# A change to a kernel

A Trainium2 kernel in Tile for eight cores. Each change is traced through the code before it is run; then its result is given, and at the end why.

## The inputs

From the reference program:

~~~python
kernel_name = 'mk_seq_postln_d1_jaxref_r4_2717a1'
~~~

The reference program's inputs, by name, type and shape, before any split over the cores:

~~~text
L0_attn_x: bfloat16 [16, 1024, 256]
L0_attn_Wq: bfloat16 [256, 256]
L0_attn_bq: bfloat16 [256]
L0_attn_Wk: bfloat16 [256, 256]
L0_attn_bk: bfloat16 [256]
L0_attn_Wv: bfloat16 [256, 256]
L0_attn_bv: bfloat16 [256]
L0_attn_Wo: bfloat16 [256, 256]
L0_attn_bo: bfloat16 [256]
L0_ffn_W1: bfloat16 [1024, 256]
L0_ffn_b1: bfloat16 [1024]
L0_ffn_W2: bfloat16 [256, 1024]
L0_ffn_b2: bfloat16 [256]
~~~

## The kernel

This version passes the check below.

~~~python
import math
import numpy as np
import ml_dtypes
import concourse.bass as bass
from concourse import mybir
BF = mybir.dt.bfloat16
F32 = mybir.dt.float32
AF = mybir.ActivationFunctionType
OP = mybir.AluOpType
AX = mybir.AxisListType
PSUM = bass.MemoryType.PSUM
B, S, D, H, HD, DFF = 2, 1024, 256, 16, 16, 1024
EPS_LN = 1e-5
EPS_Q = 1e-5
ALPHA = 1.5
VW = 32
RATE = 0.78
LIM = 100
def input_shard_spec():
    return {"L0_attn_x": (("core_a", "core_b", "hbm"), None, None)}
def _tables():
    inv = 1.0 / 10000.0 ** (np.arange(0, HD, 2, dtype=np.float32) / HD)
    fr = np.outer(np.arange(S, dtype=np.float32), inv.astype(np.float32))
    cos, sin = np.cos(fr), np.sin(fr)
    j = (np.arange(128) % HD) // 2
    sign = np.where(np.arange(128) % 2 == 0, -1.0, 1.0)
    ct = cos[:, j].T.astype(np.float32)
    st = (sin[:, j].T * sign[:, None]).astype(np.float32)
    tab = np.stack([ct.reshape(128, 2, 512), st.reshape(128, 2, 512)], axis=2)
    return np.ascontiguousarray(tab.reshape(128, 2048))
def _selectors():
    p = np.arange(128)
    r = p % 32
    sel = np.zeros((128, 8 + 128), np.float32)
    for par in range(2):
        own = (r // 16) == par
        slot = r == (16 if par == 0 else 0)
        sel[:, par * 4 + 0] = own
        sel[:, par * 4 + 1] = slot
        sel[:, par * 4 + 2] = ~slot
        sel[:, par * 4 + 3] = slot
        for i in range(128):
            if own[i]:
                sel[i, 8 + (i // 32) * 32 + (16 if par == 0 else 0)] = -ALPHA / 256.0
    return sel
def kernel(tc, ins, outs):
    nc = tc.nc
    x_d = ins["L0_attn_x"]
    out_d = outs[0]
    bf = ml_dtypes.bfloat16
    idm_np = np.zeros((128, 256), np.float32)
    idm_np[:, 0:128] = np.eye(128)
    idm_np[np.arange(128) ^ 1, 128 + np.arange(128)] = 1.0
    idm_d = nc.inline_tensor(idm_np.astype(bf), name="c_idm")
    tab_d = nc.inline_tensor(_tables(), name="c_tab")
    sel_d = nc.inline_tensor(_selectors(), name="c_sel")
    import contextlib
    es = contextlib.ExitStack()
    with es:
        const = es.enter_context(tc.tile_pool(name="const", bufs=1))
        big = es.enter_context(tc.tile_pool(name="big", bufs=1))
        work = es.enter_context(tc.tile_pool(name="work", bufs=2))
        ptp = es.enter_context(tc.tile_pool(name="ptp", bufs=3))
        small = es.enter_context(tc.tile_pool(name="small", bufs=4))
        ps_s = es.enter_context(tc.tile_pool(name="ps_s", bufs=1, space=PSUM))
        ps_o = es.enter_context(tc.tile_pool(name="ps_o", bufs=1, space=PSUM))
        ps_m = es.enter_context(tc.tile_pool(name="ps_m", bufs=2, space=PSUM))
        idm = const.tile([128, 2, 128], BF, name="idm")
        nc.scalar.dma_start(out=idm[:], in_=idm_d[:, :].rearrange("p (r e) -> p r e", r=2))
        ident, swap = idm[:, 0, :], idm[:, 1, :]
        wT = {nm: const.tile([128, 2, D], BF, name=f"wT_{nm}") for nm in ("q", "k", "v", "o")}
        xs = [[big.tile([128, 4, D], BF, name=f"xs{b}{n}") for n in range(2)] for b in range(B)]
        xT = [[big.tile([128, 2, 512], BF, name=f"xT{b}{n}") for n in range(2)] for b in range(B)]
        w1T = const.tile([128, 2, DFF], BF, name="w1T")
        w2T = const.tile([128, 8, D], BF, name="w2T")
        ffw = work.tile([128, 4, 2048], BF, name="ev", bufs=1)
        def load_w(nm):
            nc.sync.dma_start_transpose(out=wT[nm][:], in_=ins[f"L0_attn_W{nm}"][:, :])
        def load_x(b, n):
            nc.sync.dma_start_transpose(out=xT[b][n][:], in_=x_d[b, n * 512:(n + 1) * 512, :])
        tab = [const.tile([128, 2, 512], F32, name=f"tab{n}") for n in range(2)]
        bcol = const.tile([128, 3, 2], BF, name="bcol")
        sel = const.tile([128, 8 + 128], F32, name="sel")
        tab_v = tab_d[:, :].rearrange("p (n r s) -> p n r s", n=2, r=2)
        load_x(0, 0)
        load_w("k")
        load_w("q")
        nc.scalar.dma_start(out=sel[:], in_=sel_d[:, :])
        for hf in range(2):
            nc.scalar.dma_start(out=tab[0][:, :, hf * 256:(hf + 1) * 256], in_=tab_v[:, 0, :, hf * 256:(hf + 1) * 256])
        for i, nm in ((0, "q"), (1, "k")):
            nc.gpsimd.dma_start(out=bcol[:, i, :], in_=ins[f"L0_attn_b{nm}"][:].rearrange("(m p) -> p m", p=128))
        load_w("v")
        load_x(0, 1)
        nc.sync.dma_start(out=tab[1][:], in_=tab_v[:, 1])
        load_w("o")
        nc.sync.dma_start_transpose(out=ffw[:, 0, :].rearrange("p (c f) -> p c f", c=2), in_=ins["L0_ffn_W1"][:, :])
        nc.sync.dma_start_transpose(out=ffw[:, 1, :].rearrange("p (f d) -> p f d", f=8), in_=ins["L0_ffn_W2"][:, :])
        for n in range(2):
            load_x(1, n)
        for b in range(B):
            for n in range(2):
                nc.sync.dma_start(out=xs[b][n][:], in_=x_d[b, n * 512:(n + 1) * 512, :].rearrange("(t p) d -> p t d", p=128))
        zeros = work.tile([128, 512], BF, name="rope0")
        nc.vector.memset(zeros[:], 0.0)
        warm = const.tile([128, 1], F32, name="warm")
        nc.vector.memset(warm[:], 0.0)
        nc.scalar.preload_act_table_set("natural_log_exp_and_others")
        nc.scalar.activation(out=warm[:], in_=warm[:], func=AF.Exp)
        epsln = const.tile([128, 1], F32, name="epsln")
        nc.vector.memset(epsln[:], EPS_LN)
        ones_row = const.tile([1, 128], BF, name="ones_row")
        nc.gpsimd.memset(ones_row[:], 1.0)
        ones_sq = const.tile([128, 128], F32, name="ones_sq")
        nc.gpsimd.memset(ones_sq[:], 1.0)
        mhalf = const.tile([128, 2], F32, name="mhalf")
        nc.gpsimd.memset(mhalf[:], -0.5)
        V, kT, qT = [], [], []
        for b in range(B):
            v_ = [big.tile([128, 2, H, VW], BF, name=f"V{b}{t}") for t in range(4)]
            for t in v_:
                nc.gpsimd.memset(t[:, :, :, HD + 1:VW], 0.0)
                nc.gpsimd.memset(t[:, :, :, HD:HD + 1], 1.0)
            V.append(v_)
            kT.append([[big.tile([128, 512], BF, name=f"kT{b}{g}{n}") for n in range(2)] for g in range(4)])
            qT.append([[big.tile([128, 512], BF, name=f"qT{b}{g}{n}") for n in range(2)] for g in range(4)])
        nc.gpsimd.dma_start(out=bcol[:, 2, :], in_=ins["L0_attn_bv"][:].rearrange("(m p) -> p m", p=128))
        b1c = const.tile([128, 8], BF, name="b1c")
        nc.gpsimd.dma_start(out=b1c[:], in_=ins["L0_ffn_b1"][:].rearrange("(m p) -> p m", p=128))
        rows = const.tile([1, 2, D], BF, name="rows")
        nc.gpsimd.dma_start(out=rows[:, 0, :], in_=ins["L0_attn_bo"][:].rearrange("(o d) -> o d", o=1))
        nc.gpsimd.dma_start(out=rows[:, 1, :], in_=ins["L0_ffn_b2"][:].rearrange("(o d) -> o d", o=1))
        def msb():
            return ps_m.tile([128, 512], F32, name="ms")
        def msbf(shape):
            return ps_m.tile(shape, BF, name="ms")
        def scratch(dt=F32):
            k = turn[0] = (turn[0] + 1) % 4
            if k % 2:
                return ps_m.tile([128, 512 if dt is F32 else 1024], dt, name="ms")[:, 0:512]
            return ps_s.tile([128, 3 - k // 2, 512 if dt is F32 else 1024], dt, name=f"sc{k // 2}")[:, 0, 0:512]
        def scratch_sc(dt):
            turn[0] = 1 if turn[0] in (0, 3) else 3
            return scratch(dt)
        turn = [3]
        def heat(n, src=None):
            ps = ps_o.tile([128, 512], F32, name="acc")
            for _ in range(n):
                nc.tensor.matmul(ps[:], zeros[:, 0:128] if src is None else ident, zeros[:] if src is None else src, start=True, stop=True)
        bias2 = const.tile([128, 2, 2, 2], F32, name="bias2")
        def prep_bias():
            ps = msb()
            for r in range(2):
                nc.tensor.matmul(ps[:, r * 4:r * 4 + 4], idm[:, r, :], bcol[:, 0:2, :].rearrange("p i m -> p (i m)"), start=True, stop=True)
            nc.vector.tensor_copy(out=bias2[:].rearrange("p i r m -> p r i m"), in_=ps[:, 0:8].rearrange("p (r i m) -> p r i m", r=2, i=2))
        bvb = const.tile([128, 2, 128], BF, name="bvb")
        bo_bc = const.tile([128, D], F32, name="bo_bc")
        b2_bc = const.tile([128, D], F32, name="b2_bc")
        def prep_rows():
            for c in range(2):
                nc.gpsimd.tensor_copy(out=bvb[:, c, :], in_=bcol[:, 2, c:c + 1].to_broadcast([128, 128]))
            yield -2
            ps = msb()
            for c in range(2):
                nc.tensor.matmul(ps[:, 0:D], bvb[:, c, :], wT["o"][:, c, :], start=(c == 0), stop=False)
            nc.tensor.matmul(ps[:, 0:D], ones_row[:], rows[:, 0, :], start=False, stop=True)
            nc.vector.tensor_copy(out=bo_bc[:], in_=ps[:, 0:D])
            yield 1
            ps = msb()
            nc.tensor.matmul(ps[:, 0:D], ones_row[:], rows[:, 1, :], start=True, stop=True)
            nc.vector.tensor_copy(out=b2_bc[:], in_=ps[:, 0:D])
            yield 1
        comp = {}
        def stat(nm, m, r, c):
            return (wR if r else wT)[nm][:, c, m * 128:(m + 1) * 128]
        wR = {nm: const.tile([128, 2, D], BF, name=f"wR_{nm}") for nm in ("q", "k")}
        def prep_rot(nm, m, copy):
            dst, src = [t[:].rearrange("p c (m e t) -> p c m e t", m=2, t=2)[:, :, m] for t in (wR[nm], wT[nm])]
            for t in range(2):
                copy(out=dst[:, :, :, t], in_=src[:, :, :, 1 - t])
        def proj(b, nm, m, n, early=False):
            i = 0 if nm == "q" else 1
            cp = work.tile([128, 512], BF, name=f"cp_{nm}{m}{n}", bufs=1)
            comp[(b, nm, m, n)] = cp
            ab = []
            for r in range(2):
                ps = scratch() if early is True else msb()[:]
                for c in range(2):
                    nc.tensor.matmul(ps, stat(nm, m, r, c), xT[b][n][:, c, :], start=(c == 0), stop=(c == 1))
                t = work.tile([128, 512], F32, name=f"rope{r}")
                nc.vector.scalar_tensor_tensor(out=t[:], in0=ps, scalar=bias2[:, i, r, m:m + 1], in1=tab[n][:, r, :], op0=OP.add, op1=OP.mult)
                ab.append(t)
                if r == 0:
                    yield 1
            eng = nc.vector if early and nm == "q" else nc.gpsimd
            eng.tensor_tensor(out=cp[:], in0=ab[0][:], in1=ab[1][:], op=OP.add)
            yield 1
        def k_split(b, m, par, n, eng=None):
            (eng or nc.gpsimd).tensor_scalar(out=kT[b][m * 2 + par][n][:], in0=comp[(b, "k", m, n)][:], scalar1=sel[:, par * 4:par * 4 + 1], scalar2=sel[:, par * 4 + 1:par * 4 + 2], op0=OP.mult, op1=OP.add)
        wsel = {}
        def wsel_piece(b, m, early=False):
            ks = small.tile([128, 1], F32, name="ks")
            if early:
                junk = work.tile([128, 256], BF, name="aq1", bufs=1)
                nc.scalar.activation(out=junk[:], in_=comp[(b, "k", m, 0)][:, 0:256], func=AF.Abs, accum_out=ks[:])
            else:
                nc.vector.tensor_reduce(out=ks[:], in_=comp[(b, "k", m, 0)][:, 0:256], axis=AX.X, op=OP.add, apply_absolute_value=True)
            w = work.tile([128, 128], BF, name=f"wsel{m}", bufs=1)
            nc.vector.tensor_scalar(out=w[:], in0=sel[:, 8:136], scalar1=ks[:], scalar2=None, op0=OP.mult)
            wsel[(b, m)] = w
        absq = {}
        def abs_piece(b, m, n, early=False):
            aq = work.tile([128, 512], BF, name=f"aq{n}", bufs=1)
            cq = comp[(b, "q", m, n)]
            if early:
                nc.scalar.activation(out=aq[:], in_=cq[:], func=AF.Abs)
            else:
                nc.vector.tensor_scalar(out=aq[:].bitcast(mybir.dt.int16), in0=cq[:].bitcast(mybir.dt.int16), scalar1=0x7FFF, scalar2=None, op0=OP.bitwise_and)
            absq[(b, m, n)] = aq
        def q_split(b, m, n, pars=(0, 1)):
            ps = msb()[:]
            nc.tensor.matmul(ps, wsel[(b, m)][:], absq[(b, m, n)][:], start=True, stop=True)
            for par in pars:
                nc.vector.scalar_tensor_tensor(out=qT[b][m * 2 + par][n][:], in0=ps, scalar=sel[:, par * 4 + 3:par * 4 + 4], in1=comp[(b, "q", m, n)][:], op0=OP.mult, op1=OP.add)
        def v_piece(b, t2):
            ps = msb()
            for u in range(2):
                t = t2 * 2 + u
                for c in range(2):
                    nc.tensor.matmul(ps[:, u * D:(u + 1) * D], xT[b][t // 4][:, c, (t % 4) * 128:(t % 4 + 1) * 128], wT["v"][:, c, :], start=(c == 0), stop=(c == 1))
            nc.vector.tensor_copy(out=V[b][t2][:, :, :, 0:HD], in_=ps[:].rearrange("p (u h d) -> p u h d", u=2, d=HD))
        def quant(src, n, nm):
            s = small.tile([128, 2], F32, name="gs")
            flat = ffw[:, src, :]
            for hf in range(2):
                nc.vector.tensor_reduce(out=s[:, hf:hf + 1], in_=flat[:, hf * 1024:(hf + 1) * 1024], axis=AX.X, op=OP.add, apply_absolute_value=True)
                yield -1 - 2 * hf
            ps = msb()
            nc.tensor.matmul(ps[:, 0:2], ones_sq[:], s[:], start=True, stop=True)
            th = const.tile([128, 4], F32, name=f"th_{nm}")
            nc.vector.tensor_reduce(out=th[:, 2:3], in_=ps[:, 0:2], axis=AX.X, op=OP.add)
            nc.vector.tensor_scalar(out=th[:, 0:1], in0=th[:, 2:3], scalar1=0.5 / n, scalar2=0.5 * EPS_Q, op0=OP.mult, op1=OP.add)
            nc.vector.tensor_scalar(out=th[:, 1:2], in0=th[:, 0:1], scalar1=-1.0, scalar2=None, op0=OP.mult)
            yield -1
            neg = ffw[:, 2, :]
            qf = w2T[:].rearrange("p f d -> p (f d)") if src else w1T[:].rearrange("p c f -> p (c f)")
            nc.vector.tensor_scalar(out=neg, in0=flat, scalar1=th[:, 1:2], scalar2=None, op0=OP.is_lt)
            yield -1
            nc.vector.tensor_scalar(out=qf, in0=flat, scalar1=th[:, 0:1], scalar2=None, op0=OP.is_gt)
            yield -1
            nc.gpsimd.tensor_tensor(out=qf, in0=qf, in1=neg, op=OP.subtract)
            yield -1
        def late_prep():
            yield from prep_rows()
            yield from quant(0, 1024.0 * 256.0, "w1")
            yield from quant(1, 1024.0 * 256.0, "w2")
        chunks = [(0, 0, 512), (0, 512, 512), (1, 0, 256), (1, 256, 256), (1, 512, 128), (1, 640, 128), (1, 768, 128), (1, 896, 128)]
        steps, ends = [], []
        flow = []
        for ci, (b, q0, nq) in enumerate(chunks):
            flow += [(ci, g, kc, j) for g in range(4) for kc in range(8 * nq // 512) for j in range(4)]
            ends.append(len(flow))
        while sum(map(len, steps)) < len(flow):
            at = sum(map(len, steps))
            steps.append(flow[at:at + (2 if len(steps) % 2 else 3)])
        nsteps = len(steps)
        ends = [next(i for i in range(nsteps) if sum(map(len, steps[:i + 1])) >= e) for e in ends]
        rden = const.tile([128, B * S // 128 * H], F32, name="rden")
        rbase = [sum(c[2] for c in chunks[:ci]) // 128 * H for ci in range(len(chunks))]
        o_t, pts, acc = {}, {}, {}
        def scores(i, us=None):
            us = steps[i] if us is None else us
            ps = ps_s.tile([128, 3 - i % 2, 512], F32, name=f"sc{i % 2}")
            for kk in range(4):
                for a, (ci, g, kc, j) in enumerate(us):
                    b, q0, nq = chunks[ci]
                    kpu = 512 // nq
                    if kk >= kpu:
                        continue
                    kt = kc * kpu + kk
                    r = slice(32 * j, 32 * j + 32)
                    nc.tensor.matmul(
                        ps[:, a, kk * nq:(kk + 1) * nq], kT[b][g][kt // 4][r, (kt % 4) * 128:(kt % 4 + 1) * 128],
                        qT[b][g][q0 // 512][r, q0 % 512:q0 % 512 + nq], start=True, stop=True)
            pt = ptp.tile([128, 3 - i % 2, 512], BF, name=f"pt{i % 2}")
            nc.scalar.activation(out=pt[:, 0:len(us), :], in_=ps[:, 0:len(us), :], func=AF.Exp, scale=0.25)
            for a, u in enumerate(us):
                pts[u] = pt[:, a, :]
        def pv(u):
            ci, g, kc, j = u
            b, q0, nq = chunks[ci]
            kpu, nqt = 512 // nq, nq // 128
            pt = pts.pop(u)
            if kc == 0 and j == 0:
                acc[(ci, g)] = (ps_o.tile([128, nqt, 4, VW], F32, name="acc"), [])
            a, st = acc[(ci, g)]
            h = (g // 2) * 8 + 2 * j + g % 2
            for kk in range(kpu):
                kt = kc * kpu + kk
                for qt in range(nqt):
                    is_st = kt == 0 and j == 0 and qt == 0
                    col = kk * nq + qt * 128
                    ins_ = nc.tensor.matmul(
                        a[:, qt, j, :], pt[:, col:col + 128], V[b][kt // 2][:, kt % 2, h, :],
                        start=is_st, stop=(kt == 7 and j == 3 and qt == nqt - 1), skip_group_check=True)
                    if is_st:
                        st.append(ins_)
                    elif kt == 0:
                        tc.add_manual_dep(ins_.ins, st[0].ins.name, mybir.DependencyInfo(mybir.DependencyClass.NoSync, mybir.DependencyReason.DATA), reason="bank start")
            if kt == 7 and j == 3:
                if g == 0:
                    o_t[ci] = work.tile([128, nqt, D], BF, name="o_t")
                r0 = rbase[ci] + g * 4 * nqt
                r = rden[:, r0:r0 + 4 * nqt].rearrange("p (a c) -> p a c", c=4)
                nc.vector.reciprocal(out=r, in_=a[:, :, :, HD])
                ov = o_t[ci][:].rearrange("p q (m j e d) -> p q m j e d", m=2, j=4, e=2)[:, :, g // 2, :, g % 2, :]
                nc.vector.tensor_tensor(out=ov, in0=a[:, :, :, 0:HD], in1=r.unsqueeze(3).to_broadcast([128, nqt, 4, HD]), op=OP.mult)
        def rstd_of(mv, n):
            r = small.tile([128, 2], F32, name="rstd", bufs=4)
            nc.gpsimd.tensor_scalar(out=r[:, 0:n], in0=mv[:, 0:n, 1], scalar1=EPS_LN, scalar2=None, op0=OP.add)
            nc.gpsimd.tensor_tensor(out=r[:, 0:n], in0=r[:, 0:n], in1=mhalf[:, 0:n], op=OP.pow)
            return r
        def tail(ci):
            b, q0, nq = chunks[ci]
            nqt = nq // 128
            lag = 1 if nq == 128 else 2
            pairs = [list(range(a, min(a + 2, nqt))) for a in range(0, nqt, 2)]
            o = o_t[ci]
            x_ = xs[b][q0 // 512]
            xb = work.tile([128, nqt, D], F32, name=f"xb{ci % 2}", bufs=1)
            for qt in range(nqt):
                nc.gpsimd.tensor_tensor(out=xb[:, qt, :], in0=x_[:, q0 % 512 // 128 + qt, :], in1=bo_bc[:], op=OP.add)
            def transposed(src, nm):
                ps = msbf([128, 2, nq])
                for qt in range(nqt):
                    for c in range(2):
                        nc.tensor.transpose(ps[:, c, qt * 128:(qt + 1) * 128], src[:, qt, c * 128:(c + 1) * 128], ident)
                t = work.tile([128, 2, nq], BF, name=nm)
                nc.vector.tensor_copy(out=t[:], in_=ps[:])
                return t
            def norm(qts, t, mv, r, dst):
                for u, qt in enumerate(qts):
                    nc.vector.tensor_scalar(out=dst[:, qt, :], in0=t[:, u, :], scalar1=mv[:, u, 0:1], scalar2=r[:, u:u + 1], op0=OP.subtract, op1=OP.mult)
            def stats(ps, res, qts):
                n = len(qts)
                t = work.tile([128, 2, D], F32, name=f"t1{ci % 2}")
                nc.vector.tensor_tensor(out=t[:, 0:n, :], in0=ps[:, 0:n * D].rearrange("p (u d) -> p u d", u=n), in1=res[:, qts[0]:qts[0] + n, :], op=OP.add)
                mv = small.tile([128, 2, 2], F32, name="mv", bufs=4)
                for u in range(n):
                    bs = small.tile([128, 6], F32, name="bs")
                    nc.vector.bn_stats(out=bs[:], in_=t[:, u, :])
                    nc.vector.bn_aggr(out=mv[:, u, :], in_=bs[:])
                return t, mv, rstd_of(mv, n)
            oT = transposed(o, "oT")
            yield lag
            x1 = work.tile([128, nqt, D], BF, name="x1")
            xr = work.tile([128, nqt, D], F32, name=f"xb{ci % 2}", bufs=1)
            pend = []
            for qts in pairs:
                ps = msb()
                for u, qt in enumerate(qts):
                    for c in range(2):
                        nc.tensor.matmul(ps[:, u * D:(u + 1) * D], oT[:, c, qt * 128:(qt + 1) * 128], wT["o"][:, c, :], start=(c == 0), stop=(c == 1))
                pend.append((qts,) + stats(ps, xb, qts))
                yield 1 + (qts is pairs[-1])
            for qts, t, mv, r in pend:
                norm(qts, t, mv, r, x1)
                for qt in qts:
                    nc.gpsimd.tensor_tensor(out=xr[:, qt, :], in0=x1[:, qt, :], in1=b2_bc[:], op=OP.add)
                yield -lag if qts is pairs[-1] else -1
            x1T = transposed(x1, "x1T")
            yield lag
            hT = work.tile([128, 8, nq], BF, name=f"hT{ci % 2}", bufs=1)
            fpb = 512 // nq
            for f0 in range(0, 8, fpb):
                ps = msb()
                for f in range(f0, f0 + fpb):
                    o_ = (f - f0) * nq
                    for c in range(2):
                        nc.tensor.matmul(ps[:, o_:o_ + nq], w1T[:, c, f * 128:(f + 1) * 128], x1T[:, c, :], start=(c == 0), stop=(c == 1))
                for f in range(f0, f0 + fpb):
                    o_ = (f - f0) * nq
                    nc.vector.tensor_scalar(out=hT[:, f, :], in0=ps[:, o_:o_ + nq], scalar1=b1c[:, f:f + 1], scalar2=0.0, op0=OP.add, op1=OP.max)
                yield 1 + f0 // (8 - fpb)
            ob = work.tile([128, nqt, D], BF, name="ob")
            pend = []
            for qts in pairs:
                ps = msb()
                n = 0
                for u, qt in enumerate(qts):
                    for f in range(8):
                        nc.tensor.matmul(ps[:, u * D:(u + 1) * D], hT[:, f, qt * 128:(qt + 1) * 128], w2T[:, f, :], start=(f == 0), stop=(f == 7))
                        n += 1
                        if n % 4 == 0 and n < 8 * len(qts):
                            yield 1
                pend.append((qts,) + stats(ps, xr, qts))
                yield 1 + (qts is pairs[-1])
            for qts, t, mv, r in pend:
                norm(qts, t, mv, r, ob)
            send(ci, ob)
            yield 1
        def last_tail(ci):
            b, q0, nq = chunks[ci]
            n, c0 = q0 // 512, q0 % 512
            ps1 = msb()[:, 0:D]
            for c in range(2):
                nc.tensor.matmul(ps1, bvb[:, c, :], wT["o"][:, c, :], start=(c == 0), stop=False, skip_group_check=True)
            nc.tensor.matmul(ps1, ones_row[:], rows[:, 0, :], start=False, stop=False, skip_group_check=True)
            for c in range(2):
                nc.tensor.matmul(ps1[:, c * 128:(c + 1) * 128], xT[b][n][:, c, c0:c0 + 128], ident, start=False, stop=False, skip_group_check=True)
            yield 0
            def transposed(src, nm):
                ps = scratch_sc(BF)
                for c in range(2):
                    nc.tensor.transpose(ps[:, c * 128:(c + 1) * 128], src[:, 0, c * 128:(c + 1) * 128], ident)
                t = work.tile([128, 2, 128], BF, name=nm)
                nc.vector.tensor_copy(out=t[:].rearrange("p c q -> p (c q)"), in_=ps[:, 0:256])
                return t
            def norm(ps, dst):
                bs = small.tile([128, 6], F32, name="bs")
                nc.vector.bn_stats(out=bs[:], in_=ps)
                mv = small.tile([128, 2], F32, name="mv", bufs=4)
                nc.vector.bn_aggr(out=mv[:], in_=bs[:])
                r = small.tile([128, 2], F32, name="rstd", bufs=4)
                nc.scalar.activation(out=r[:, 0:1], in_=mv[:, 1:2], func=AF.Ln, bias=epsln[:])
                nc.scalar.activation(out=r[:, 1:2], in_=r[:, 0:1], func=AF.Exp, scale=-0.5)
                nc.vector.tensor_scalar(out=dst, in0=ps, scalar1=mv[:, 0:1], scalar2=r[:, 1:2], op0=OP.subtract, op1=OP.mult)
            oT = transposed(o_t[ci], "oT")
            check(1, rbase[-1], B * S // 128 * H)
            yield 1
            for c in range(2):
                nc.tensor.matmul(ps1, oT[:, c, :], wT["o"][:, c, :], start=False, stop=(c == 1), skip_group_check=True)
            x1 = work.tile([128, 1, D], BF, name="x1")
            norm(ps1, x1[:, 0, :])
            yield 4
            x1T = transposed(x1, "x1T")
            yield 1
            hT = work.tile([128, 8, nq], BF, name=f"hT{ci % 2}", bufs=1)
            for k in range(4):
                ps = scratch()
                for u in range(2):
                    f = k * 2 + u
                    for c in range(2):
                        nc.tensor.matmul(ps[:, u * 128:(u + 1) * 128], w1T[:, c, f * 128:(f + 1) * 128], x1T[:, c, :], start=(c == 0), stop=(c == 1))
                for u in range(2):
                    f = k * 2 + u
                    if k % 2:
                        nc.scalar.activation(out=hT[:, f, :], in_=ps[:, u * 128:(u + 1) * 128], func=AF.Relu, bias=b1c[:, f:f + 1])
                    else:
                        nc.vector.tensor_scalar(out=hT[:, f, :], in0=ps[:, u * 128:(u + 1) * 128], scalar1=b1c[:, f:f + 1], scalar2=0.0, op0=OP.add, op1=OP.max)
            ob = work.tile([128, 1, D + 2], BF, name="ob")
            bank = ps_o.tile([128, 512], F32, name="acc")
            ps2 = bank[:, 0:D]
            nc.tensor.matmul(ps2, ones_row[:], rows[:, 1, :], start=True, stop=False, skip_group_check=True)
            for c in range(2):
                nc.tensor.matmul(ps2[:, c * 128:(c + 1) * 128], x1T[:, c, :], ident, start=False, stop=False, skip_group_check=True)
            ps = scratch()
            nc.tensor.matmul(ps[:, 0:2], ones_sq[:], okay[:], start=True, stop=True)
            nc.vector.tensor_reduce(out=okay[:, 0:1], in_=ps[:, 0:2], axis=AX.X, op=OP.add)
            nc.vector.tensor_scalar(out=ob[:, 0, D:D + 2], in0=okay[:, 0:1].to_broadcast([128, 2]), scalar1=255.5, scalar2=None, op0=OP.is_lt)
            for f in range(8):
                nc.tensor.matmul(ps2, hT[:, f, :], w2T[:, f, :], start=False, stop=(f == 7), skip_group_check=True)
            norm(ps2, ob[:, 0, 0:D])
            return send(ci, ob, D + 2)
        def send(ci, ob, wide=D):
            b, q0, nq = chunks[ci]
            nqt = nq // 128
            ev = work.tile([128, 8, nqt, wide], BF, name="ev" if nq > 128 else "evs", bufs=1 if nq > 128 else 2)
            with tc.collective(replica_groups=[list(range(8))], shared_outs=[ev[:]], sems=1) as cc:
                (recv,) = cc.sems
                cc.remote_dma_broadcast_einops(ev[:].rearrange("p r t d -> p r (t d)"), ob[:].rearrange("p t d -> p (t d)"), remote_sem=recv, repeat="R p f -> S p R f")
                cc.wait_inc(recv, 16, acquire=[ev[:]])
            dst = out_d[:, :, :].rearrange("(r b) s d -> b r s d", b=2)[b][:, q0:q0 + nq, :].rearrange("r (t p) d -> p r t d", p=128)
            last = ci == len(chunks) - 1
            if nqt == 1:
                for hf in range(2):
                    (nc.scalar if last and hf else nc.sync).dma_start(out=dst[:, hf * 4:(hf + 1) * 4, 0, :], in_=ev[:, hf * 4:(hf + 1) * 4, 0, 0:D])
            else:
                for r in range(8):
                    nc.sync.dma_start(out=dst[:, r], in_=ev[:, r, :, :])
            return ev
        def drain(gen):
            for _ in gen:
                pass
        es.enter_context(tc.manual_schedule(engines={mybir.EngineType.PE, mybir.EngineType.Activation, mybir.EngineType.DVE}))
        heat(8)
        prep_bias()
        prep_rot("k", 0, nc.vector.tensor_copy)
        prep_rot("q", 0, nc.scalar.copy)
        for nm in ("k", "q"):
            prep_rot(nm, 1, nc.gpsimd.tensor_copy)
        def rope_part(nm, lo, hi, banks):
            i = 0 if nm == "q" else 1
            if (0, nm, 0, 0) not in comp:
                comp[(0, nm, 0, 0)] = work.tile([128, 512], BF, name=f"cp_{nm}00", bufs=1)
            ab = []
            for r in range(2):
                ps = banks()[:, 0:hi - lo]
                for c in range(2):
                    nc.tensor.matmul(ps, stat(nm, 0, r, c), xT[0][0][:, c, lo:hi], start=(c == 0), stop=(c == 1))
                t = work.tile([128, 512], F32, name=f"rope{r}")
                nc.vector.scalar_tensor_tensor(out=t[:, 0:hi - lo], in0=ps, scalar=bias2[:, i, r, 0:1], in1=tab[0][:, r, lo:hi], op0=OP.add, op1=OP.mult)
                ab.append(t[:, 0:hi - lo])
            nc.vector.tensor_tensor(out=comp[(0, nm, 0, 0)][:, lo:hi], in0=ab[0], in1=ab[1], op=OP.add)
        def k_part(lo, hi):
            nc.scalar.activation(out=kT[0][0][0][:, lo:hi], in_=comp[(0, "k", 0, 0)][:, lo:hi], func=AF.Identity, scale=sel[:, 0:1], bias=sel[:, 1:2])
        def shift_part(lo, hi):
            ps = scratch()[:, 0:hi - lo]
            nc.tensor.matmul(ps, wsel[(0, 0)][:], absq[(0, 0, 0)][:, lo:hi], start=True, stop=True)
            nc.vector.scalar_tensor_tensor(out=qT[0][0][0][:, lo:hi], in0=ps, scalar=sel[:, 3:4], in1=comp[(0, "q", 0, 0)][:, lo:hi], op0=OP.mult, op1=OP.add)
        absq[(0, 0, 0)] = work.tile([128, 512], BF, name="aq0", bufs=1)
        def abs_part(lo, hi):
            nc.scalar.activation(out=absq[(0, 0, 0)][:, lo:hi], in_=comp[(0, "q", 0, 0)][:, lo:hi], func=AF.Abs)
        rope_part("k", 0, 256, scratch)
        heat(1)
        rope_part("q", 0, 256, scratch)
        heat(1)
        wsel_piece(0, 0, early=True)
        abs_part(0, 256)
        rope_part("q", 256, 512, scratch)
        heat(2)
        shift_part(0, 256)
        k_part(0, 256)
        abs_part(256, 512)
        heat(2)
        shift_part(256, 512)
        spare = [ps_s.tile([128, 2, 512], F32, name="sc1")[:, 0, :], msb()]
        rope_part("k", 256, 512, lambda: spare.pop(0))
        def rest0():
            b = 0
            k_part(256, 512)
            v_piece(b, 0)
            yield 1
            yield from proj(b, "k", 0, 1, early=2)
            v_piece(b, 1)
            yield 1
            k_split(b, 0, 0, 1, nc.vector)
            v_piece(b, 2)
            yield 1
            k_split(b, 0, 1, 0)
            q_split(b, 0, 0, pars=(1,))
            k_split(b, 0, 1, 1)
            yield 1
            v_piece(b, 3)
            yield 1
            yield from proj(b, "k", 1, 0)
            yield from proj(b, "q", 1, 0)
            wsel_piece(b, 1)
            yield from proj(b, "k", 1, 1)
            abs_piece(b, 1, 0)
            k_split(b, 1, 0, 0)
            k_split(b, 1, 1, 0)
            yield 2
            q_split(b, 1, 0)
            k_split(b, 1, 0, 1)
            k_split(b, 1, 1, 1)
            yield 1
            yield from proj(b, "q", 0, 1)
            yield from proj(b, "q", 1, 1)
            abs_piece(b, 0, 1)
            yield 1
            q_split(b, 0, 1)
            abs_piece(b, 1, 1)
            yield 1
            q_split(b, 1, 1)
            yield 1
        def batch(b):
            for m in range(2):
                yield from proj(b, "k", m, 0)
                yield from proj(b, "k", m, 1)
                wsel_piece(b, m)
                yield from proj(b, "q", m, 0)
                k_split(b, m, 0, 0)
                k_split(b, m, 1, 0)
                yield from proj(b, "q", m, 1)
                k_split(b, m, 0, 1)
                k_split(b, m, 1, 1)
                abs_piece(b, m, 0)
                if m == 0:
                    for t2 in range(2):
                        v_piece(b, t2)
                        yield 1
                abs_piece(b, m, 1)
                if m == 0:
                    for t2 in range(2):
                        v_piece(b, t2 + 2)
                        yield 1
                else:
                    yield 2
                for n in range(2):
                    q_split(b, m, n)
                    yield 2
        okay = const.tile([128, 2], F32, name="okay")
        flag = const.tile([128, 1], mybir.dt.int32, name="flag")
        def check(part, lo, hi):
            a = work.tile([128, B * S // 128 * H], F32, name="cp_k00", bufs=1)
            nc.vector.tensor_scalar(out=a[:, lo:hi], in0=rden[:, lo:hi], scalar1=2.0 ** -LIM, scalar2=None, op0=OP.is_ge)
            nc.vector.scalar_tensor_tensor(out=a[:, lo:hi], in0=rden[:, lo:hi], scalar=2.0 ** LIM, in1=a[:, lo:hi], op0=OP.is_le, op1=OP.mult)
            nc.vector.tensor_reduce(out=okay[:, part:part + 1], in_=a[:, lo:hi], axis=AX.X, op=OP.min)
        def guard_early():
            check(0, 0, rbase[-1])
            yield 1
        def exact_shift(b, m, par, n):
            g = m * 2 + par
            mask = sel[:, par * 4 + 2:par * 4 + 3]
            slot = 16 if par == 0 else 0
            qz = work.tile([128, 512], BF, name="cp_q00", bufs=1)
            nc.vector.tensor_scalar(out=qz[:], in0=qT[b][g][n][:], scalar1=mask, scalar2=None, op0=OP.mult)
            mx = work.tile([128, 4, 4], F32, name="cp_q01", bufs=1)
            for qt in range(4):
                for j in range(4):
                    ps = ps_s.tile([128, 2, 512], F32, name="sc1")
                    r = slice(32 * j, 32 * j + 32)
                    for kn in range(2):
                        nc.tensor.matmul(ps[:, kn, :], qz[r, qt * 128:(qt + 1) * 128], kT[b][g][kn][r, :], start=True, stop=True)
                    nc.vector.tensor_reduce(out=mx[:, qt, j:j + 1], in_=ps[:], axis=AX.XY, op=OP.max)
            spread = work.tile([128, 4, 4, 32], BF, name="cp_k01", bufs=1)
            nc.vector.memset(spread[:], 0.0)
            nc.vector.tensor_scalar(out=spread[:, :, :, slot], in0=mx[:], scalar1=-1.0, scalar2=None, op0=OP.mult)
            ps = msbf([128, 512])
            for qt in range(4):
                nc.tensor.transpose(ps[:, qt * 128:(qt + 1) * 128], spread[:, qt, :, :].rearrange("p j r -> p (j r)"), ident)
            nc.vector.scalar_tensor_tensor(out=qT[b][g][n][:], in0=qT[b][g][n][:], scalar=mask, in1=ps[:], op0=OP.mult, op1=OP.add)
        def replay():
            for b in range(B):
                for m in range(2):
                    for par in range(2):
                        for n in range(2):
                            exact_shift(b, m, par, n)
            acc.clear()
            for ci in range(len(chunks)):
                us = [u for u in flow if u[0] == ci]
                for i in range(0, len(us), 2):
                    scores(1, us[i:i + 2])
                    for u in us[i:i + 2]:
                        pv(u)
                drain(tail(ci))
        todo = [(0, rest0), (0, late_prep), (0, lambda: batch(1))]
        todo += [(ends[c] + 3, lambda c=c: tail(c)) for c in range(len(chunks) - 1)]
        todo.append((ends[-2] + 3, guard_early))
        active = []
        credit, need = [0.0], [0.0]
        ctab = xT[0][0][:, 0, :]
        def fill(i):
            while len(active) < 2 and todo and todo[0][0] <= i:
                active.append([todo.pop(0)[1](), 0])
            need[0] += 400
            credit[0] = min(credit[0] + (1.0 if i < 24 or i >= ends[2] else RATE), 2.0)
            if credit[0] < 1.0:
                return idle(i)
            for ent in list(active):
                if ent[1] > i:
                    continue
                try:
                    lag = next(ent[0])
                    ent[1] = i + abs(lag)
                    if lag < 0:
                        return idle(i)
                    credit[0] -= 1.0
                    need[0] = max(need[0] - 1000, -800)
                    return
                except StopIteration:
                    active.remove(ent)
            idle(i)
        def idle(i):
            n = min(int(need[0]) // 448 + 1, 2) if need[0] > (600 if i % 2 else 0) else 0
            need[0] -= n * 448
            for _ in range(n):
                nc.tensor.matmul(msb()[:, 0:448], ident, ctab[:, 0:448], start=True, stop=True)
        queue, done = [], []
        scores(0)
        for i in range(nsteps):
            if i + 1 < nsteps:
                scores(i + 1)
            if i > 0:
                queue += [(i - 1, u) for u in steps[i - 1]]
                while queue:
                    at, u = queue[0]
                    if u[2] == 0 and u[3] == 0 and i < at + 3 and any(v[1] != u[1] or v[0] != u[0] for _, v in done[-1:]):
                        break
                    queue.pop(0)
                    done.append((at, u))
                    pv(u)
            fill(i)
        def more():
            while todo or active:
                if not active:
                    active.append([todo.pop(0)[1](), 0])
                try:
                    next(active[0][0])
                    return
                except StopIteration:
                    active.pop(0)
            heat(1, w1T[:, 0, 0:512])
        end = last_tail(len(chunks) - 1)
        next(end)
        for u in [u for _, u in queue] + steps[-1]:
            pv(u)
        while True:
            try:
                for _ in range(next(end)):
                    more()
            except StopIteration as stop:
                everyone = stop.value
                break
        while todo or active:
            more()
        nc.vector.tensor_reduce(out=flag[:], in_=everyone[:, :, 0, D:D + 2], axis=AX.XY, op=OP.max)
        with tc.If(nc.values_load(flag[0:1, 0:1], min_val=0, max_val=1) > 0):
            replay()
~~~

## The check

Each version is built for the chip and then run in the instruction-level simulator with its race detector on. The run must end, and the outputs must be finite and agree with the reference within bounds. A version can fail by a data race, a semaphore race, a deadlock, NaN or inf, wrong values, a read of memory that it has not written, or a refusal by the build. The simulator fills memory that was never written with NaN and refuses most reads of bytes that still belong to an earlier tile. Tile gives a tile its slot at its first write; tiles of one tag take their slots in the order in which the code first writes them, while other ready work may be reordered; a deadlock over slots is found when the kernel is built. The race detector takes semaphore waits and drains, with what follows from them, as order. Queue order serves between TensorE's matmuls and transposes, except in the row-tile case below; on another engine it does not order a compute instruction's write after an earlier compute instruction's read, whatever the distance. It also counts as data races, when nothing orders them, two engines on one PSUM bank and 32-partition quadrant, reads included; two matmuls from different row tiles of one tiling mode into one bank and quadrant; and two Pool instructions in which different Q7 cores both read or both write the same 16 partitions, the cores being counted from each operand's start partition. A wait on an engine's compute instruction covers its earlier compute instructions. Most reads of SBUF or PSUM bytes last written under another tensor's name are refused, padding included.

## Change 1, to the kernel above

~~~diff
--- before.py
+++ after.py
@@ -397,8 +397,12 @@
                 yield 1 + (qts is pairs[-1])
             for qts, t, mv, r in pend:
                 norm(qts, t, mv, r, ob)
-            send(ci, ob)
-            yield 1
+            if ci == len(chunks) - 2:
+                held.append(ob)
+            else:
+                send(ci, ob)
+            yield -1
+        held = []
         def last_tail(ci):
             b, q0, nq = chunks[ci]
             n, c0 = q0 // 512, q0 % 512
@@ -426,8 +430,18 @@
                 nc.scalar.activation(out=r[:, 1:2], in_=r[:, 0:1], func=AF.Exp, scale=-0.5)
                 nc.vector.tensor_scalar(out=dst, in0=ps, scalar1=mv[:, 0:1], scalar2=r[:, 1:2], op0=OP.subtract, op1=OP.mult)
             oT = transposed(o_t[ci], "oT")
-            check(1, rbase[-1], B * S // 128 * H)
-            yield 1
+            check(1, rbase[-2], B * S // 128 * H)
+            ps = scratch()
+            nc.tensor.matmul(ps[:, 0:2], ones_sq[:], okay[:], start=True, stop=True)
+            tot = small.tile([128, 1], F32, name="ks")
+            nc.vector.tensor_reduce(out=tot[:], in_=ps[:, 0:2], axis=AX.X, op=OP.add)
+            bad = work.tile([128, 32], BF, name="wsel1", bufs=1)
+            ball = work.tile([128, 8, 32], BF, name="wsel0", bufs=1)
+            nc.vector.tensor_scalar(out=bad[:], in0=tot[:].to_broadcast([128, 32]), scalar1=255.5, scalar2=None, op0=OP.is_lt)
+            yield 1
+            while not held:
+                more()
+            send(ci - 1, held[0], (bad, ball))
             for c in range(2):
                 nc.tensor.matmul(ps1, oT[:, c, :], wT["o"][:, c, :], start=False, stop=(c == 1), skip_group_check=True)
             x1 = work.tile([128, 1, D], BF, name="x1")
@@ -448,37 +462,36 @@
                         nc.scalar.activation(out=hT[:, f, :], in_=ps[:, u * 128:(u + 1) * 128], func=AF.Relu, bias=b1c[:, f:f + 1])
                     else:
                         nc.vector.tensor_scalar(out=hT[:, f, :], in0=ps[:, u * 128:(u + 1) * 128], scalar1=b1c[:, f:f + 1], scalar2=0.0, op0=OP.add, op1=OP.max)
-            ob = work.tile([128, 1, D + 2], BF, name="ob")
+            ob = work.tile([128, 1, D], BF, name="ob")
             bank = ps_o.tile([128, 512], F32, name="acc")
             ps2 = bank[:, 0:D]
             nc.tensor.matmul(ps2, ones_row[:], rows[:, 1, :], start=True, stop=False, skip_group_check=True)
             for c in range(2):
                 nc.tensor.matmul(ps2[:, c * 128:(c + 1) * 128], x1T[:, c, :], ident, start=False, stop=False, skip_group_check=True)
-            ps = scratch()
-            nc.tensor.matmul(ps[:, 0:2], ones_sq[:], okay[:], start=True, stop=True)
-            nc.vector.tensor_reduce(out=okay[:, 0:1], in_=ps[:, 0:2], axis=AX.X, op=OP.add)
-            nc.vector.tensor_scalar(out=ob[:, 0, D:D + 2], in0=okay[:, 0:1].to_broadcast([128, 2]), scalar1=255.5, scalar2=None, op0=OP.is_lt)
             for f in range(8):
                 nc.tensor.matmul(ps2, hT[:, f, :], w2T[:, f, :], start=False, stop=(f == 7), skip_group_check=True)
-            norm(ps2, ob[:, 0, 0:D])
-            return send(ci, ob, D + 2)
-        def send(ci, ob, wide=D):
+            nc.vector.tensor_reduce(out=flag[:], in_=ball[:], axis=AX.XY, op=OP.max)
+            norm(ps2, ob[:, 0, :])
+            send(ci, ob)
+        def send(ci, ob, extra=None):
             b, q0, nq = chunks[ci]
             nqt = nq // 128
-            ev = work.tile([128, 8, nqt, wide], BF, name="ev" if nq > 128 else "evs", bufs=1 if nq > 128 else 2)
-            with tc.collective(replica_groups=[list(range(8))], shared_outs=[ev[:]], sems=1) as cc:
+            ev = work.tile([128, 8, nqt, D], BF, name="ev" if nq > 128 else "evs", bufs=1 if nq > 128 else 2)
+            outs_ = [ev[:]] + ([extra[1][:]] if extra else [])
+            with tc.collective(replica_groups=[list(range(8))], shared_outs=outs_, sems=1) as cc:
                 (recv,) = cc.sems
                 cc.remote_dma_broadcast_einops(ev[:].rearrange("p r t d -> p r (t d)"), ob[:].rearrange("p t d -> p (t d)"), remote_sem=recv, repeat="R p f -> S p R f")
-                cc.wait_inc(recv, 16, acquire=[ev[:]])
+                if extra:
+                    cc.remote_dma_broadcast_einops(extra[1][:], extra[0][:], remote_sem=recv, repeat="R p f -> S p R f")
+                cc.wait_inc(recv, 16 * len(outs_), acquire=outs_)
             dst = out_d[:, :, :].rearrange("(r b) s d -> b r s d", b=2)[b][:, q0:q0 + nq, :].rearrange("r (t p) d -> p r t d", p=128)
             last = ci == len(chunks) - 1
             if nqt == 1:
                 for hf in range(2):
-                    (nc.scalar if last and hf else nc.sync).dma_start(out=dst[:, hf * 4:(hf + 1) * 4, 0, :], in_=ev[:, hf * 4:(hf + 1) * 4, 0, 0:D])
+                    (nc.scalar if last and hf else nc.sync).dma_start(out=dst[:, hf * 4:(hf + 1) * 4, 0, :], in_=ev[:, hf * 4:(hf + 1) * 4, 0, :])
             else:
                 for r in range(8):
                     nc.sync.dma_start(out=dst[:, r], in_=ev[:, r, :, :])
-            return ev
         def drain(gen):
             for _ in gen:
                 pass
@@ -598,7 +611,7 @@
             nc.vector.scalar_tensor_tensor(out=a[:, lo:hi], in0=rden[:, lo:hi], scalar=2.0 ** LIM, in1=a[:, lo:hi], op0=OP.is_le, op1=OP.mult)
             nc.vector.tensor_reduce(out=okay[:, part:part + 1], in_=a[:, lo:hi], axis=AX.X, op=OP.min)
         def guard_early():
-            check(0, 0, rbase[-1])
+            check(0, 0, rbase[-2])
             yield 1
         def exact_shift(b, m, par, n):
             g = m * 2 + par
@@ -637,7 +650,7 @@
                 drain(tail(ci))
         todo = [(0, rest0), (0, late_prep), (0, lambda: batch(1))]
         todo += [(ends[c] + 3, lambda c=c: tail(c)) for c in range(len(chunks) - 1)]
-        todo.append((ends[-2] + 3, guard_early))
+        todo.insert(-1, (ends[-3] + 6, guard_early))
         active = []
         credit, need = [0.0], [0.0]
         ctab = xT[0][0][:, 0, :]
@@ -681,7 +694,8 @@
                     queue.pop(0)
                     done.append((at, u))
                     pv(u)
-            fill(i)
+            if i < nsteps - 1:
+                fill(i)
         def more():
             while todo or active:
                 if not active:
@@ -700,11 +714,7 @@
             try:
                 for _ in range(next(end)):
                     more()
-            except StopIteration as stop:
-                everyone = stop.value
+            except StopIteration:
                 break
-        while todo or active:
-            more()
-        nc.vector.tensor_reduce(out=flag[:], in_=everyone[:, :, 0, D:D + 2], axis=AX.XY, op=OP.max)
         with tc.If(nc.values_load(flag[0:1, 0:1], min_val=0, max_val=1) > 0):
             replay()
~~~

### Trace

1. Hunks in order.
 - `tail`: chunk 6's `ob` goes to `held`, not `send`; the last yield becomes -1.
 - `last_tail`, first part: `check(1, rbase[-2], ...)`; a new `ps = scratch()` (PSUM) for the `okay` matmul; `tot` (tag ks), `bad` (wsel1), `ball` (wsel0); `while not held: more()`; then the chunk 6 send.
 - `last_tail`, end: `ob` narrowed to D, the old `okay` sum removed, `flag` reduced from `ball`.
 - `send`: optional second broadcast, wait 16 or 32.
 - `guard_early`: range to `rbase[-2]`, moved before tail(6), due `ends[-3] + 6`.
 - Main loop: no `fill` at the last step. The final drain and `everyone` go.

2. Ranges. The chunk sums before chunk 6 give 1792 rows, so `rbase[-2]` = 1792/128*16 = 224, and the total is 256. Part 0 covers columns 0..223 and part 1 covers 224..255. Outside `replay`, every `pv` that writes those columns is emitted before `check(1)`. The ranges meet.

3. Step numbers. Even steps hold 3 units, odd steps 2; the last, step 204, holds the 2 left. Cumulative units are 128, 256, 320, 384, 416, 448, 480, 512. `ends` is therefore 50, 102, 127, 153, 166, 178, 191, 204, and nsteps = 205. tail(5) is due at 181, the guard at 184, tail(6) at 194. The last `fill` is now fill(203).

4. Is `okay[:, 0]` written before the new matmul reads it? That needs the `fill` run by hand. From i = 127 on, credit gains 1.0 each step, so each call can serve one entry, with the earliest in `active` first.
 - tail(1) starts at 105. Its eight hidden pieces run at 115-119 and 121-123 on the 0.78 rate, its second products at 125-132, its send at 134.
 - tail(2) is first served at 133, then at 135, 137, 139, 141-144, 146-149, 151. It ends before 156.
 - tail(3): 156, 158, 160, 162, 164-167, 169-172, send at 174.
 - tail(4), due 169, is first served at 173, then 175, 177, 178, 179, 180, 182, 183, send at 185.
 - tail(5): 181, 184, 186, 187, 188, 189, 191, 192, send at 194.
 - The guard enters at 187 and is served at 190.
 So column 0 is written long before; `okay` closes by `check(0, 0, rbase[-2])` at 190.

5. Where does tail(6) stand after fill(203)? It enters at 194, where tail(5) takes the call. Served: 195 (oT, lag 1), 196 (stats, lag 2), 198 (norm, -1), 199 (x1T, 1), 200 (f0=0, 1), 201 (f0=4, lag 1 + 4//4 = 2), 203. The call at 203 runs `ps = msb()` and four `hT`/`w2T` matmuls, then stops at `if n % 4 == 0 and n < 8 * len(qts): yield 1`, with n = 4. Its PSUM tile is written and half accumulated; the reader, `stats(ps, xr, qts)`, is not emitted yet. At i = 204 the new `if i < nsteps - 1:` skips the call that would have finished it.

6. Slots of tag "ms". The pool is `ps_m`, `bufs=2`. Slot one: tail(6)'s open `ps`. Slot two: `ps1 = msb()[:, 0:D]` in `last_tail`, written at the first `next(end)` and read only by `norm(ps1, ...)`, after the held loop. The remaining `pv` calls use tag "acc" only. Both slots are held.

7. Which bank does the new `ps = scratch()` take? `transposed` calls `scratch_sc`, which sets `turn` to 1 or 3, so its own `scratch` gets k = 2 or 0, a bank of `ps_s`. The next `scratch` therefore gets k = 3 or 1, whichever `turn` came before. `if k % 2: return ps_m.tile(... name="ms")`: a third "ms" tile.

8. Can a slot come free first? The new matmul `nc.tensor.matmul(ps[:, 0:2], ones_sq[:], okay[:], ...)` is emitted before `yield 1`, hence before any `more()`.
 - tail(6)'s slot needs its last four matmuls and the DVE add in `stats`; those are emitted by `more()`, later on PE.
 - `ps1`'s slot needs the oT/`wT["o"]` matmuls and `norm`, later still.
 - `tc.manual_schedule(engines={PE, Activation, DVE})` keeps these engines in code order, so PE cannot run tail(6)'s rest ahead of the waiting matmul. How `manual_schedule` works inside is not printed; its name, its engine set and the placement of instructions all rest on emitted order.
 The matmul waits for a slot whose release lies behind it on PE: a cycle over slots.

9. Did the previous version have this? There the `okay` matmul came after `norm(ps1, ...)`, so `ps1` was free, and fill(204) had already emitted tail(6)'s last four matmuls and `stats`. Before that only `scratch_sc` ran with `ps1` open. Both guards are gone together here.

10. Remaining places.
 - `ball` is 512 bytes and the tag takes the larger size; growth is trivial. `bad` is written by DVE before the broadcast, and `ball` is acquired by `wait_inc(recv, 16 * len(outs_), ...)`, 32 for two broadcasts, before `flag` reads it.
 - The removed drain: `while not held` runs every earlier generator, and after `held.append(ob)` tail(6) holds no work.
 - `replay` would leave chunk 6 unsent, since `drain(tail(6))` only appends. That matters only if the flag is set, which the drawn inputs are not shown to do.

11. Weighing. The slot cycle follows from the printed counters and is met at build, before any value exists. The untaken replay fault ranks behind it. The residual doubt is a miscounted `fill` step: one step either way leaves tail(6) with no open tile. The forecast is a deadlock over the two "ms" slots.

Verdict before the run: it deadlocks (chance of passing: 15 in 100).

### Result

The version deadlocked.

~~~text
concourse.bass_interp.DeadlockException: Deadlock detected!
Tile ms_5327 (needed by I-5328, InstMatmult from kernel.py::435) is waiting for a slot of tag 'ms' (without tag= or offset=, a tile's tag is its name) of pool 'ps_m' (bufs=2); all of that tag's slots are held by ms_5272, ms_5302.
If the tiles on a line above must be live at the same time, raise bufs= for their tag or give some of them another tag.
Core 0, ins I-5330, InstTensorReduce from kernel.py::437 deadlocked waiting for instruction I-5328, InstMatmult from kernel.py::435 to complete in instruction I-5330
Core 0, ins I-5333, InstTensorScalarPtr from kernel.py::440 deadlocked waiting for instruction I-5330, InstTensorReduce from kernel.py::437 to complete in instruction I-5333
Core 0, ins I-5334, InstMatmult from kernel.py::392 deadlocked waiting for instruction I-5328, InstMatmult from kernel.py::435 to start in instruction I-5334
Core 0, ins I-5335, InstMatmult from kernel.py::392 deadlocked waiting for instruction I-5334, InstMatmult from kernel.py::392 to start in instruction I-5335
Core 0, ins I-5336, InstMatmult from kernel.py::392 deadlocked waiting for instruction I-5335, InstMatmult from kernel.py::392 to start in instruction I-5336
Core 0, ins I-5339, InstTensorTensor from kernel.py::347 deadlocked waiting for instruction I-5337, InstMatmult from kernel.py::392 to complete in instruction I-5339
Core 0, ins I-5339, InstTensorTensor from kernel.py::347 deadlocked waiting for instruction I-5333, InstTensorScalarPtr from kernel.py::440 to start in instruction I-5339
Core 0, ins I-5342, InstBNStats from kernel.py::351 deadlocked waiting for instruction I-5339, InstTensorTensor from kernel.py::347 to complete in instruction I-5342
Core 0, ins I-5343, InstBNStatsAggregate from kernel.py::352 deadlocked wai
~~~

## Trying a fix

Steps 5 to 8 found it: ms_5328's role is played by ms_5327, the `okay` sum of I-5328, while ms_5272 and ms_5302 hold `ps_m`. A bank outside `ps_m` is needed; `scratch_sc` supplies one in place. Step 10's unsent replay chunk 6 is mended too.

~~~diff
--- before.py
+++ after.py
@@ -398,5 +398,5 @@
             for qts, t, mv, r in pend:
                 norm(qts, t, mv, r, ob)
-            if ci == len(chunks) - 2:
+            if ci == len(chunks) - 2 and not held:
                 held.append(ob)
             else:
@@ -432,5 +432,5 @@
             oT = transposed(o_t[ci], "oT")
             check(1, rbase[-2], B * S // 128 * H)
-            ps = scratch()
+            ps = scratch_sc(F32)
             nc.tensor.matmul(ps[:, 0:2], ones_sq[:], okay[:], start=True, stop=True)
             tot = small.tile([128, 1], F32, name="ks")
~~~

`scratch_sc(F32)` takes the `ps_s` tag that `oT` did not take, free once its last Exp has read it, so PE reaches the rest of tail(6) and both "ms" tiles drain. The later `scratch` calls still alternate tags. In `replay`, `held` is full, so chunk 6 is sent there as before change 1. The remaining risk is a fault in the two-broadcast collective or the reused `wsel` tags, which the deadlock would have hidden. Chance of passing: 85 in 100.

The patched version passed the check.

The run confirms that no tile is left waiting for a slot that never comes free and that the two-broadcast collective and the `wsel` tags pass; nothing ran on a chip. The patch removes the cycle and gives up no part of the change. "A bank outside `ps_m` is needed" is too strong: emitting the sum after `while not held: more()` would also break the cycle, since tail(6)'s slot is released by work emitted before it there. "ms_5328's role is played by ms_5327" is false: the message names no ms_5328; ms_5327 is the tile that I-5328 needs. `and not held` is not proven: no output shows the `replay` arm running.

## Why change 1 failed

The deciding rule is that a tile whose tag has all its slots held waits until one is released. `manual_schedule` keeps TensorE in the emitted order here, so when every such release needs TensorE work emitted behind the request, none ever comes. It rests on the statement of the check, the code and the message. Before the change two things protected these lines: fill(204) emitted the rest of tail(6)'s products and `stats`, and the sum came after `norm(ps1, ...)`.

On a chip. The build stops while the instructions are being ordered, so no program exists and nothing reaches a chip.

The trace in hindsight. The forecast was right. Step 5 decided it, with steps 6 to 8. Step 8 rested on the unprinted inside of `manual_schedule`; the message settles it, since I-5334 waits for I-5328 to start. The doubt of step 11 about a miscounted step is settled too: the four 392 matmuls left, I-5334 to I-5337, match n = 4. The second fault of step 10, `replay` only appending chunk 6 to `held`, is addressed in the patched version by `and not held`: `held` has its one entry by then, so `tail` goes to `send`. The output does not show that arm running.

To carry over. When a change moves work that draws from a rotating PSUM allocator, or skips a step of an interleaved generator, list which tiles of that tag are written at the new place while their last use is not yet emitted. Compare that list with `bufs`. If they fill it, check that at least one slot can be released without work emitted behind the request on an engine that keeps the emitted order.
